# A change to a kernel

A Trainium2 kernel in raw Bass. Each change is traced through the code before it is run; then its result is given, and at the end why.

## The inputs

From the reference program:

~~~python
kernel_name = 'mk_xattn_seq_d1_seqx_r2_ee4a18'
_drawn_inputs = setup_inputs
def setup_inputs(seed: int=0):
    np.random.seed(seed)
    _w = jnp.asarray
    def _rec_inputs():
        import jax
        import jax.numpy as jnp
        _rk = jax.random.key(seed)
        x = 7.22e-05 + 1 * jax.random.normal(jax.random.fold_in(_rk, 1), (32, 512, 512), jnp.float32)
        _lenS = 512 - jax.random.randint(jax.random.fold_in(_rk, 7), (32,), 0, max(1, 512 // 4) + 1, jnp.int32)
        _lenS2 = 77 - jax.random.randint(jax.random.fold_in(_rk, 8), (32,), 0, max(1, 77 // 4) + 1, jnp.int32)
        _ctx_1024P = jax.random.normal(jax.random.fold_in(_rk, 11), (32, 16, 512), jnp.float32)
        _ctx_1024c = jax.random.dirichlet(jax.random.fold_in(_rk, 511), 0.3 * jnp.ones((16,), jnp.float32), (32, 77))
        _ctx_1024t = jnp.einsum('bsk,bkd->bsd', _ctx_1024c, _ctx_1024P)
        _ctx_1024t = _ctx_1024t * jax.lax.rsqrt(jnp.mean(jnp.square(_ctx_1024t)) + 1e-12) * 0.953939
        ctx_1024 = 4.13588e-05 + 0.999923 * (_ctx_1024t + 0.3 * jax.random.normal(jax.random.fold_in(_rk, 611), (32, 77, 512), jnp.float32))
        return (x, ctx_1024)
    x, ctx_1024 = _rec_inputs()
    def _L0_xattn_setup():
        import jax, jax.numpy as jnp
        import numpy as np
        EPS = 1e-06
        ROPE_BASE = 10000.0
        def rmsnorm(x, w):
            return x * jax.lax.rsqrt(jnp.mean(x * x, axis=-1, keepdims=True) + EPS) * w
        def rope(t, offset, head_dim):
            T = t.shape[1]
            half = head_dim // 2
            inv_freq = 1.0 / ROPE_BASE ** (jnp.arange(0, half, dtype=jnp.float32) / half)
            pos = jnp.arange(T, dtype=jnp.float32) + offset
            ang = pos[:, None] * inv_freq[None, :]
            cos = jnp.concatenate([jnp.cos(ang), jnp.cos(ang)], axis=-1)[None, :, None, :]
            sin = jnp.concatenate([jnp.sin(ang), jnp.sin(ang)], axis=-1)[None, :, None, :]
            t1, t2 = (t[..., :half], t[..., half:])
            rot = jnp.concatenate([-t2, t1], axis=-1)
            return t * cos + rot * sin
        key = jax.random.key(seed)
        ks = jax.random.split(key, 6)
        B, Td, Te, d = (4, 1024, 1024, 512)
        s = 1.0 / np.sqrt(d)
        return {'x': jax.random.normal(ks[0], (B, Td, d), jnp.float32), 'encoder_out': jax.random.normal(ks[1], (B, Te, d), jnp.float32), 'norm_w': jnp.ones((d,), jnp.float32), 'Wq': jax.random.normal(ks[2], (d, d), jnp.float32) * s, 'Wkv': jax.random.normal(ks[3], (2 * d, d), jnp.float32) * s, 'Wo': jax.random.normal(ks[4], (d, d), jnp.float32) * s, 'decoder_offset': 0}
    _L0_xattn_all = _L0_xattn_setup()
    _L0_xattn_in = {k: v for k, v in _L0_xattn_all.items() if k in ('norm_w', 'Wq', 'Wkv', 'Wo')}
    del _L0_xattn_all
    return {'x': x, 'ctx_1024': ctx_1024, 'L0_xattn_norm_w': _L0_xattn_in['norm_w'], 'L0_xattn_Wq': _L0_xattn_in['Wq'], 'L0_xattn_Wkv': _L0_xattn_in['Wkv'], 'L0_xattn_Wo': _L0_xattn_in['Wo']}
def setup_inputs(seed=0):
    import zlib
    import numpy as np
    out = dict(_drawn_inputs(seed))
    spreads = {'L0_xattn_norm_w': (1.0, 0.2)}
    factors = {}
    for name, (base, spread) in spreads.items():
        noise = np.random.default_rng([zlib.crc32(name.encode()), seed]).standard_normal(out[name].shape)
        drawn = base * np.exp(spread * noise) if base else spread * noise
        out[name] = jnp.asarray(drawn.astype(out[name].dtype))
    for name, factor in factors.items():
        out[name] = (out[name] * factor).astype(out[name].dtype)
    return out
~~~

## The kernel

This version passes the check below. Parts that the changes do not touch are left out, as marked.

~~~python
from contextlib import ExitStack
import concourse.bass as bass
from concourse import mybir
F32 = mybir.dt.float32
F16 = mybir.dt.float16
ALU = mybir.AluOpType
ACT = mybir.ActivationFunctionType
AX = mybir.AxisListType
ABSMAX = bass.bass_isa.ReduceOp.absmax
P = 128
B, T, D = 32, 512, 512
S = 77
H, HD = 16, 32
KT = D // P
TT = T // P
G = H * HD // P
J = P // HD
UNITS = B * G
NTOK = B * S
CT = (NTOK + P - 1) // P
KCHUNK = (T // S) * S
EPS = 1e-6
TINY = 1e-30
W_TOP = 64.0
H_GAIN = 64.0
Q_TOP = 0.125
Q_GAIN = Q_TOP / (W_TOP * H_GAIN)
K_TOP = 8.0
O_TOP = 256.0
STACK = 3 * HD + 2
FIRST, LAST = -3, B + 2
LOOP_FROM, LOOP_TO = 4, B - 4
LO_V = 1
SWAP = [(d + HD // 2) % HD for d in range(HD)]
C_ID, C_COSQ, C_SINQ = 0, P, P + T
C_COSK, C_SINK = P + 2 * T, P + 2 * T + S
C_END = P + 2 * T + 2 * S
def shape_constants():
# ... lines 39 to 43 left out
    feature = np.arange(P) % HD
    sign = np.where(feature < half, -1.0, 1.0).astype(np.float32)[:, None]
    column = np.arange(T)
    q_pos = (TT * (column % P) + column // P).astype(np.float32)
    q_ang = freq.astype(np.float32)[feature % half][:, None] * q_pos[None, :]
    k_ang = freq.astype(np.float32)[feature % half][:, None] * np.arange(S, dtype=np.float32)[None, :]
    c[:, C_COSQ:C_COSQ + T] = np.cos(q_ang) * np.float32(Q_GAIN)
    c[:, C_SINQ:C_SINQ + T] = np.sin(q_ang) * sign * np.float32(Q_GAIN)
    c[:, C_COSK:C_COSK + S] = np.cos(k_ang)
    c[:, C_SINK:C_SINK + S] = np.sin(k_ang) * sign
    return c
def wait_from_first(eng, sem, value):
    if not isinstance(value, int) or value > 0:
        eng.wait_ge(sem, value)
class Slot:
    def __init__(self, pair, parity, g, steady):
        self.pair, self.parity, self.g, self.steady = pair, parity, g, steady
        self.i = 2 * pair + parity
        self.s = 4 * self.i + g
    def has(self, lag):
        return self.steady or 0 <= self.s - lag < UNITS
    def batch_ok(self, ahead):
        return self.steady or 0 <= self.i + ahead < B
    def unit(self, lag):
        ahead, g = divmod(self.g - lag, G)
        return self.i + ahead, self.pair + (self.parity + ahead) // 2, (self.parity + ahead) % 2, g
    def batch(self, ahead):
        return self.i + ahead, self.pair + (self.parity + ahead) // 2, (self.parity + ahead) % 2
class Input:
    def __init__(self, nc, ctx, x, ident):
        sb = lambda name, shape, dt=F32: ctx.enter_context(nc.sbuf_tensor(name, shape, dt))
        sem = lambda name: ctx.enter_context(nc.semaphore(name))
# ... lines 76 to 92 left out
        self.h_hi = sem("h_hi")
        self.h_lo = sem("h_lo")
    def square(self, act, t):
        b, half, par, j = t.unit(-9)
        if j == 0:
            act.wait_ge(self.x_got[par], 16 * (half + 1))
        wait_from_first(act, self.squared, t.s + 9)
        wait_from_first(act, self.rstd_b, t.s + 6)
        self.nc.scalar.activation(self.junk[:, :], self.x_in[:, par, j, :], ACT.Square, scale=D ** -0.5 / H_GAIN,
                                  accum_out=self.sumsq[:, j:j + 1]).then_inc(self.squared, 1)
    def root(self, pool, t):
        b, half, par, j = t.unit(-9)
        pool.wait_ge(self.squared, t.s + 10)
        self.nc.gpsimd.tensor_tensor(self.mean_eps[:, j:j + 1], self.sumsq[:, j:j + 1], self.scaled_eps[:, :],
                                     ALU.add).then_inc(self.rstd_a, 1)
        pool.wait_ge(self.rstd_a, t.s + 10)
        wait_from_first(pool, self.normed, t.s + 6)
        self.nc.gpsimd.tensor_tensor(self.rstd[:, j:j + 1], self.mean_eps[:, j:j + 1], self.minus_half[:, :],
                                     ALU.pow).then_inc(self.rstd_b, 1)
    def normalise(self, act, t):
        b, half, par, j = t.unit(-8)
        act.wait_ge(self.rstd_b, t.s + 9)
        if j == 0:
            wait_from_first(act, self.turned, 4 * (b - 2) + 4)
        self.nc.scalar.activation(self.x_norm[:, par, j, :], self.x_in[:, par, j, :], ACT.Copy,
                                  scale=self.rstd[:, j:j + 1]).then_inc(self.normed, 1)
    def turn(self, pe, t, bank):
        b, half, par = t.batch(1)
        for j in range(TT):
            mm = self.nc.tensor.transpose(bank[:, j * P:(j + 1) * P],
                                          self.x_norm[:, par, j, t.g * P:(t.g + 1) * P], self.ident)
        mm.then_inc(self.turned, 1)
    def high(self, act, t, bank):
        b, half, par = t.batch(1)
        act.wait_ge(self.turned, t.s + 5)
        self.nc.scalar.activation(self.h_t[:, par, 0, t.g, :], bank[:, :], ACT.Copy).then_inc(self.h_hi, 1)
    def low(self, dve, t, bank):
        b, half, par = t.batch(1)
        dve.wait_ge(self.h_hi, t.s + 5)
        self.nc.vector.tensor_tensor(self.h_t[:, par, 1, t.g, :], bank[:, :], self.h_t[:, par, 0, t.g, :],
                                     ALU.subtract).then_inc(self.h_lo, 1)
def setup_block(nc, sb_keep, inp, x_ctx, norm_w, w_q, w_kv, w_o, consts_in, k_hi_dram, k_lo_dram, v_dram):
    consts, wq, wo, scales = sb_keep
    ident = consts[:, C_ID:C_ID + P]
    V, K, Q, O = range(4)
    mats = [w_kv[D:2 * D, :], w_kv[0:D, :], w_q, w_o]
    chunks = [(c, min(KCHUNK, NTOK - c)) for c in range(0, NTOK, KCHUNK)]
    k_items = [(q, m) for q in range(len(chunks)) for m in range(G)]
    NK = len(k_items)
    fill = [Slot(i // 2, i % 2, g, False) for i in range(FIRST, 0) for g in range(G)]
    CRING = 6
    BANKS, DIAGS = 3, 4
    def tokens(t):
        return min(P, NTOK - t * P)
    order = [("square", 0), ("norm", 0), ("gain", V), ("turn", "c", 0, 0), ("square", 1), ("norm", 1), ("turn", "c", 1, 0)]
    order += [("turn", "w", V, k) for k in range(KT)] + [("square", 2), ("gain", K)]
    beside = {t: [("turn", "w", K, t)] for t in range(KT)}
    for n in range(2 * KT):
        beside.setdefault(1 + n, []).append(("w_square", *divmod(n, KT)))
    beside.setdefault(CT - 7, []).append(("gain", Q))
    for k in range(KT):
        beside.setdefault(CT - 6 + k, []).append(("turn", "w", Q, k))
    beside.setdefault(CT - 4, []).append(("gain", O))
    for k in range(KT):
        beside.setdefault(CT - 2 + k // 2, []).append(("turn", "w", O, k))
    for q, (c, cols) in enumerate(chunks):
        beside.setdefault(min((c + cols + P - 1) // P, CT - 1), []).append(("table", q))
    for t in range(CT):
        if t + 3 < CT:
            order.append(("square", t + 3))
        if t + 2 < CT:
            order.append(("norm", t + 2))
        order.append(("value", t))
        if t + 2 < CT:
            order.append(("turn", "c", t + 2, 0))
        order.append(("spread", t))
        order += beside.get(t, [])
    order.append(("scales",))
    for n in range(NK):
        order.append(("key", n))
        order += [("fill", fill[f]) for f in range(n * len(fill) // (NK - G), (n + 1) * len(fill) // (NK - G)) if f < len(fill)]
    turns = [step for step in order if step[0] == "turn"]
    number = {step: z for z, step in enumerate(turns)}
    with ExitStack() as ctx:
        sb = lambda name, shape, dt=F32: ctx.enter_context(nc.sbuf_tensor(name, shape, dt))
        sem = lambda name: ctx.enter_context(nc.semaphore(name))
        ps = lambda name, shape: ctx.enter_context(nc.psum_tensor(name, shape, F32))
        w_nat = sb("w_nat", [P, 2, KT, D])
        kv_t = sb("kv_t", [P, 2, 2, KT, D], F16)
        w_col = sb("w_col", [P, KT])
        q_col = sb("q_col", [P, KT])
        c_nat = sb("c_nat", [P, CRING, D])
        c_norm = sb("c_norm", [P, 2, D])
        c_t = sb("c_t", [P, 2, KT, NTOK], F16)
        c_mean = sb("c_mean", [P, CT])
        c_floor = sb("c_floor", [P, CT])
        c_scale = sb("c_scale", [P, CT])
        c_size = sb("c_size", [P, CT])
        c_diag = sb("c_diag", [P, DIAGS, P])
        n_row = sb("n_row", [P, NTOK])
        n_sin = sb("n_sin", [P, NTOK])
        v_row = sb("v_row", [P, 2, D])
        swapped = sb("k_swapped", [P, 2, KCHUNK])
        cos_part = sb("k_cos_part", [P, 2, KCHUNK])
        sin_part = sb("k_sin_part", [P, 2, KCHUNK])
        k_rot = sb("k_rot", [P, 2, KCHUNK])
        k_part = sb("k_part", [P, 2, 2, KCHUNK], F16)
        s_junk = sb("s_junk", [P, D], F16)
        w_square = sb("w_square", [P, 2 * KT])
        ones = sb("ones", [P, P])
        tiny = sb("tiny", [P, 1])
        halves = sb("halves", [P, 2])
        tops = sb("tops", [P, 8])
        top_all = sb("top_all", [P, 8])
        w_top = sb("w_top", [P, 4])
        inv = sb("inv", [P, 4])
        gain = sb("gain", [P, 4])
        bound2 = sb("bound2", [P, 2])
        root = sb("root", [P, 2])
        bound = sb("bound", [P, 2])
        bound_inv = sb("bound_inv", [P, 2])
        k_gain = sb("k_gain", [P, 1])
        product = sb("product", [P, 2])
        tp = ps("tp", [P, BANKS, D])
        hp = ps("hp", [P, T])
        kp = ps("kp", [P, 2, D])
        vp = ps("vp", [P, 2, D])
        ident_in, const_in, col_in = sem("ident_in"), sem("const_in"), sem("col_in")
        set_ready = sem("set_ready")
        w_in = [sem(f"w_in{n}") for n in range(2)]
        c_in = [sem(f"c_in{n}") for n in range(CRING)]
        c_squared = sem("c_squared")
# ... lines 225 to 236 left out
        hi_done = sem("hi_done")
        lo_done = sem("lo_done")
        v_done = sem("v_done")
        v_copied = sem("v_copied")
        v_out = [sem(f"v_out{n}") for n in range(2)]
        row_top_in, row_top_out = sem("row_top_in"), sem("row_top_out")
        bounded2 = sem("bounded2")
        rooted = sem("rooted")
        scaled = sem("scaled")
        step_done = sem("step_done")
        sined, tabled = sem("sined"), sem("tabled")
        k_done = sem("k_done")
        k_read = sem("k_read")
        k_sin = sem("k_sin")
        k_full = sem("k_full")
        k_hi = sem("k_hi")
        k_lo = sem("k_lo")
        k_out = [sem(f"k_out{n}") for n in range(2)]
        block = ctx.enter_context(nc.Block())
        def size(n):
            return chunks[k_items[n][0]][1]
        def key_sum(eng, do, n):
            eng.wait_ge(k_read, n + 1)
            eng.wait_ge(k_sin, n + 1)
            if n >= 2:
                eng.wait_ge(k_lo, n - 1)
            if n >= 1:
                eng.wait_ge(k_full, n)
            do.tensor_tensor(k_rot[:, n % 2, 0:size(n)], cos_part[:, n % 2, 0:size(n)],
                             sin_part[:, n % 2, 0:size(n)], ALU.add).then_inc(k_full, 1)
        @block.sync
        def _(sp):
            def load_w(m):
                if m >= 2:
                    sp.wait_ge(turned, number["turn", "w", m - 2, KT - 1] + 1)
                    sp.wait_ge(w_squared, 2 * KT)
                    sp.wait_ge(gained, m - 1)
                sp.dma_start(w_nat[:, m % 2, :, :], mats[m].rearrange("(t p) d -> p t d", p=P)).then_inc(w_in[m % 2], 16)
            def load_c(t):
                n = tokens(t)
                if t >= CRING:
                    sp.wait_ge(c_normed, t - CRING + 1)
                sp.dma_start(c_nat[0:n, t % CRING, :], x_ctx[t * P:t * P + n, :]).then_inc(c_in[t % CRING], 16)
            load_c(0)
            sp.dma_start(consts[:, C_ID:C_ID + P], consts_in[:, C_ID:C_ID + P]).then_inc(ident_in, 16)
            load_w(V)
            for t in range(1, 4):
                load_c(t)
            load_w(K)
            sp.dma_start(w_col[:, :], norm_w.rearrange("(k p) -> p k", p=P), allow_slow_non_contiguous=True).then_inc(col_in, 16)
            for t in range(4, CT):
                load_c(t)
                if t == CRING:
                    sp.dma_start(consts[:, P:C_END], consts_in[:, P:C_END]).then_inc(const_in, 16)
                if t in (CT - 6, CT - 3):
                    load_w({CT - 6: Q, CT - 3: O}[t])
            for b in range(2):
                sp.dma_start(inp.x_in[:, b, :, :], inp.x_load[b]).then_inc(inp.x_got[b], 16)
            def store_keys(n):
                q, m = k_items[n]
                c, cols = chunks[q]
                rows = slice(m * P, (m + 1) * P)
                sp.wait_ge(k_hi, n + 1)
                sp.dma_start(k_hi_dram[rows, c:c + cols], k_part[:, n % 2, 0, 0:cols]).then_inc(k_out[n % 2], 16)
                sp.wait_ge(k_lo, n + 1)
                sp.dma_start(k_lo_dram[rows, c:c + cols], k_part[:, n % 2, 1, 0:cols]).then_inc(k_out[n % 2], 16)
            for step in order:
                if step[0] == "key" and step[1] >= 2:
                    store_keys(step[1] - 2)
                elif step[0] == "fill" and step[1].i == -1 and step[1].g == 0:
                    sp.wait_ge(inp.normed, TT)
                    sp.dma_start(inp.x_in[:, 0, :, :], inp.x_load[2]).then_inc(inp.x_got[0], 16)
            store_keys(NK - 2)
            store_keys(NK - 1)
            for n in range(2):
                sp.wait_ge(k_out[n], 32 * ((NK + 1 - n) // 2))
                sp.wait_ge(v_out[n], 16 * ((CT + 1 - n) // 2))
        @block.tensor
        def _(pe):
            pe.wait_ge(ident_in, 16)
            pe.wait_ge(set_ready, 6)
            for step in order:
                if step[0] == "turn":
                    z = number[step]
                    if z >= BANKS:
                        pe.wait_ge(lo_done, z - BANKS + 1)
                    _, what, m, k = step
                    if what == "w":
                        pe.wait_ge(w_in[m % 2], 16 * (m // 2 + 1))
                        for t in range(KT):
                            mm = nc.tensor.transpose(tp[:, z % BANKS, t * P:(t + 1) * P],
                                                     w_nat[:, m % 2, t, k * P:(k + 1) * P], ident)
                    else:
                        t, n = m, tokens(m)
                        pe.wait_ge(c_normed, t + 1)
                        for k in range(KT):
                            mm = nc.tensor.transpose(tp[:, z % BANKS, k * P:k * P + n],
                                                     c_norm[0:n, t % 2, k * P:(k + 1) * P], ident[0:n, 0:n])
                    mm.then_inc(turned, 1)
                elif step[0] == "spread":
                    t, n = step[1], tokens(step[1])
                    pe.wait_ge(c_diagonal, t + 1)
                    wait_from_first(pe, n_copied, t)
                    nc.tensor.matmul(hp[:, 0:n], ones[0:n, :], c_diag[0:n, t % DIAGS, 0:n],
                                     start=True, stop=True).then_inc(n_spread, 1)
                elif step[0] == "value":
                    t, rows = step[1], tokens(step[1])
                    last = max(number["turn", "c", t, 0], number["turn", "w", V, KT - 1])
                    pe.wait_ge(lo_done, last + 1)
                    if t >= 2:
                        pe.wait_ge(v_copied, t - 1)
                    for k in range(KT):
                        for h, w in ((0, 0), (0, 1), (1, 0)):
                            mm = nc.tensor.matmul(vp[0:rows, t % 2, :], c_t[:, h, k, t * P:t * P + rows],
                                                  kv_t[:, V, w, k, :], start=(k == 0 and h == 0 and w == 0),
                                                  stop=(k == KT - 1 and h == 1))
                    mm.then_inc(v_done, 1)
                elif step[0] == "key":
                    n = step[1]
                    q, m = k_items[n]
                    c, cols = chunks[q]
                    if n == 0:
                        pe.wait_ge(lo_done, len(turns))
                    if n >= 2:
                        pe.wait_ge(k_read, n - 1)
                    for k in range(KT):
                        for w, h in ((0, 0), (0, 1), (1, 0)):
                            mm = nc.tensor.matmul(kp[:, n % 2, 0:cols], kv_t[:, K, w, k, m * P:(m + 1) * P],
                                                  c_t[:, h, k, c:c + cols], start=(k == 0 and h == 0 and w == 0),
                                                  stop=(k == KT - 1 and w == 1))
                    mm.then_inc(k_done, 1)
                elif step[0] == "fill" and step[1].batch_ok(1):
                    t = step[1]
                    if t.g == 0:
                        pe.wait_ge(inp.normed, TT)
                        pe.wait_ge(n_copied, CT)
                    wait_from_first(pe, inp.h_lo, t.s + 4)
                    inp.turn(pe, t, hp)
        def item(step):
            z = number[step]
            _, what, m, k = step
            src = tp[:, z % BANKS, :]
            if what == "c":
                n = tokens(m)
                src = src.rearrange("p (k n) -> p k n", k=KT)[:, :, 0:n]
                return src, [c_t[:, part, :, m * P:m * P + n] for part in range(2)], None
            dst = [(kv_t[:, m, part, k, :] if m in (V, K) else (wq, wo)[m - Q][:, part, k, :]) for part in range(2)]
            return src, dst, (q_col[:, k:k + 1] if m == Q else gain[:, m:m + 1])
        @block.scalar
        def _(act):
            taken = []
            def square(sem, rows, src, dst, scale):
                if taken:
                    act.wait_ge(taken[-1], taken.count(taken[-1]))
                nc.scalar.activation(s_junk[0:rows, :], src, ACT.Square, scale=scale, accum_out=dst).then_inc(sem, 1)
                taken.append(sem)
            def key_high(n):
                act.wait_ge(scaled, 1)
                act.wait_ge(k_full, n + 1)
                if n >= 2:
                    act.wait_ge(k_out[n % 2], 32 * (n // 2))
                nc.scalar.activation(k_part[:, n % 2, 0, 0:size(n)], k_rot[:, n % 2, 0:size(n)], ACT.Copy,
                                     scale=k_gain[:, :]).then_inc(k_hi, 1)
            act.wait_ge(set_ready, 6)
            for step in order:
                if step[0] == "square":
                    t, n = step[1], tokens(step[1])
                    act.wait_ge(c_in[t % CRING], 16 * (t // CRING + 1))
                    square(c_squared, n, c_nat[0:n, t % CRING, :], c_mean[0:n, t:t + 1], D ** -0.5 / H_GAIN)
                elif step[0] == "turn":
                    src, dst, scale = item(step)
                    act.wait_ge(turned, number[step] + 1)
                    if step[1] == "w":
                        act.wait_ge(gained, step[2] + 1)
                    nc.scalar.activation(dst[0], src, ACT.Copy, scale=1.0 if scale is None else scale).then_inc(hi_done, 1)
                elif step[0] == "w_square":
                    _, m, t = step
                    act.wait_ge(w_in[m % 2], 16)
                    square(w_squared, P, w_nat[:, m, t, :], w_square[:, m * KT + t:m * KT + t + 1], D ** -0.5)
                elif step[0] == "spread":
                    t, n = step[1], tokens(step[1])
                    act.wait_ge(n_spread, t + 1)
                    nc.scalar.activation(n_row[:, t * P:t * P + n], hp[:, 0:n], ACT.Copy).then_inc(n_copied, 1)
                elif step[0] == "value":
                    t, rows = step[1], tokens(step[1])
                    act.wait_ge(v_done, t + 1)
# ... lines 423 to 428 left out
                    act.dma_start(v_dram[t * P:t * P + rows, :], v_row[0:rows, t % 2, :]).then_inc(v_out[t % 2], 16)
                elif step[0] == "key" and step[1] >= 1:
                    key_high(step[1] - 1)
                elif step[0] == "fill":
                    t = step[1]
                    if t.has(-9):
# ... lines 435 to 437 left out
                    if t.has(-8):
                        inp.normalise(act, t)
            key_high(NK - 1)
        @block.gpsimd
        def _(pool):
# ... lines 443 to 445 left out
            nc.gpsimd.memset(halves[:, :], 0.5).then_inc(set_ready, 1)
            nc.gpsimd.memset(c_floor[:, CT - 1:CT], 0.0).then_inc(set_ready, 1)
            pool.wait_ge(set_ready, 6)
            reduced = 0
            for step in order:
                if step[0] == "square":
                    t, n = step[1], tokens(step[1])
# ... lines 453 to 456 left out
                    nc.gpsimd.tensor_tensor(c_scale[0:n, t:t + 1], c_floor[0:n, t:t + 1], inp.minus_half[0:n, :],
                                            ALU.pow).then_inc(c_rooted, 1)
                elif step[0] == "gain":
                    m = step[1]
                    pool.wait_ge(top_in, m + 1 + (m >= Q))
                    if m == Q:
                        nc.gpsimd.partition_all_reduce(top_all[:, 4:5], tops[:, 4:5], P, ABSMAX).then_inc(top_out, 1)
                    nc.gpsimd.partition_all_reduce(top_all[:, m:m + 1], tops[:, m:m + 1], P, ABSMAX).then_inc(top_out, 1)
                elif step[0] == "scales":
                    pool.wait_ge(row_top_in, 3)
                    nc.gpsimd.partition_all_reduce(top_all[:, 5:8], tops[:, 5:8], P, ABSMAX).then_inc(row_top_out, 1)
                    pool.wait_ge(bounded2, 1)
                    nc.gpsimd.tensor_tensor(root[:, :], bound2[:, :], halves[:, :], ALU.pow).then_inc(rooted, 1)
                elif step[0] == "key":
                    n = step[1]
                    q, m = k_items[n]
# ... lines 473 to 477 left out
                    nc.gpsimd.tensor_tensor(sin_part[:, n % 2, 0:size(n)], swapped[:, n % 2, 0:size(n)],
                                            n_sin[:, c:c + cols], ALU.mult).then_inc(k_sin, 1)
                    if n % 3 < 2:
                        key_sum(pool, nc.gpsimd, n)
                elif step[0] == "fill" and step[1].has(-9):
                    inp.root(pool, step[1])
        @block.vector
        def _(dve):
            done = [0]
            def link(instruction):
                done[0] += 1
                instruction.then_inc(step_done, 1)
                dve.wait_ge(step_done, done[0])
            def key_low(n):
                dve.wait_ge(k_hi, n + 1)
                nc.vector.scalar_tensor_tensor(out=k_part[:, n % 2, 1, 0:size(n)], in0=k_rot[:, n % 2, 0:size(n)],
                                               scalar=k_gain[:, :], in1=k_part[:, n % 2, 0, 0:size(n)],
                                               op0=ALU.mult, op1=ALU.subtract).then_inc(k_lo, 1)
            nc.vector.memset(ones[:, :], 1.0).then_inc(set_ready, 1)
            dve.wait_ge(ident_in, 16)
            for step in order:
                if step[0] == "turn":
                    src, dst, scale = item(step)
                    dve.wait_ge(hi_done, number[step] + 1)
                    if scale is None:
                        nc.vector.tensor_tensor(dst[1], src, dst[0], ALU.subtract).then_inc(lo_done, 1)
                    else:
                        nc.vector.scalar_tensor_tensor(out=dst[1], in0=src, scalar=scale, in1=dst[0],
                                                       op0=ALU.mult, op1=ALU.subtract).then_inc(lo_done, 1)
                elif step[0] == "gain":
                    m = step[1]
                    if m == Q:
# ... lines 510 to 513 left out
                    nc.vector.tensor_reduce(tops[:, m:m + 1], w_nat[:, m % 2, :, :], AX.XY, ALU.max,
                                            apply_absolute_value=True).then_inc(top_in, 1)
                    dve.wait_ge(top_out, m + 1 + (m >= Q))
                    link(nc.vector.tensor_scalar(w_top[:, m:m + 1], top_all[:, m:m + 1],
                                                 top_all[:, 4:5] if m == Q else 1.0, TINY, ALU.mult, ALU.max))
                    link(nc.vector.reciprocal(inv[:, m:m + 1], w_top[:, m:m + 1]))
                    last = nc.vector.tensor_scalar(gain[:, m:m + 1], inv[:, m:m + 1], W_TOP, None, ALU.mult)
                    if m == Q:
                        link(last)
                        last = nc.vector.tensor_scalar(q_col[:, :], w_col[:, :], gain[:, m:m + 1], None, ALU.mult)
                    last.then_inc(gained, 1)
                elif step[0] == "norm":
                    t, n = step[1], tokens(step[1])
                    dve.wait_ge(c_rooted, t + 1)
                    if t >= 2:
                        dve.wait_ge(turned, number["turn", "c", t - 2, 0] + 1)
                    nc.vector.tensor_scalar(c_norm[0:n, t % 2, :], c_nat[0:n, t % CRING, :], c_scale[0:n, t:t + 1], None,
                                            ALU.mult).then_inc(c_normed, 1)
                    nc.vector.reciprocal(c_size[0:n, t:t + 1], c_scale[0:n, t:t + 1]).then_inc(c_sized, 1)
                    dve.wait_ge(c_sized, t + 1)
                    if t >= DIAGS:
                        dve.wait_ge(n_spread, t - DIAGS + 1)
                    nc.vector.tensor_scalar(c_diag[0:n, t % DIAGS, :], ident[0:n, :], c_size[0:n, t:t + 1], None,
                                            ALU.mult).then_inc(c_diagonal, 1)
                elif step[0] == "table":
                    q = step[1]
                    c, cols = chunks[q]
                    dve.wait_ge(const_in, 16)
                    dve.wait_ge(n_copied, (c + cols + P - 1) // P)
                    n_chunk, sin_chunk = (a[:, c:c + cols].rearrange("p (b s) -> p b s", s=S) for a in (n_row, n_sin))
                    cos_k, sin_k = (consts[:, col:col + S].unsqueeze(1).to_broadcast([P, cols // S, S])
                                    for col in (C_COSK, C_SINK))
                    nc.vector.tensor_tensor(sin_chunk, n_chunk, sin_k, ALU.mult).then_inc(sined, 1)
                    dve.wait_ge(sined, q + 1)
                    nc.vector.tensor_tensor(n_chunk, n_chunk, cos_k, ALU.mult).then_inc(tabled, 1)
                elif step[0] == "scales":
                    dve.wait_ge(w_squared, 2 * KT)
                    for m in (V, K):
                        nc.vector.tensor_reduce(tops[:, 5 + m:6 + m], w_square[:, m * KT:(m + 1) * KT],
                                                AX.X, ALU.max).then_inc(row_top_in, 1)
                    dve.wait_ge(c_floored, CT)
                    nc.vector.tensor_reduce(tops[:, 7:8], c_floor[:, :], AX.X, ALU.max).then_inc(row_top_in, 1)
                    dve.wait_ge(row_top_out, 1)
                    nc.vector.tensor_scalar(bound2[:, :], top_all[:, 5:7], top_all[:, 7:8], TINY,
                                            ALU.mult, ALU.max).then_inc(bounded2, 1)
                    dve.wait_ge(rooted, 1)
                    link(nc.vector.scalar_tensor_tensor(out=bound[:, :], in0=root[:, :], scalar=D * H_GAIN, in1=gain[:, 0:2],
                                                        op0=ALU.mult, op1=ALU.mult))
                    link(nc.vector.reciprocal(bound_inv[:, :], bound[:, :]))
                    nc.vector.tensor_scalar(scales[:, 1:2], bound_inv[:, V:V + 1], O_TOP, None, ALU.mult)
                    nc.vector.tensor_scalar(k_gain[:, :], bound_inv[:, K:K + 1], K_TOP, None, ALU.mult)
                    nc.vector.tensor_scalar(product[:, 0:1], w_top[:, Q:Q + 1], w_top[:, K:K + 1],
                                            HD ** -0.5 / (Q_TOP * K_TOP * W_TOP), ALU.mult, ALU.mult)
                    link(nc.vector.tensor_scalar(product[:, 1:2], w_top[:, O:O + 1], w_top[:, V:V + 1],
                                                 1.0 / (W_TOP * W_TOP * O_TOP), ALU.mult, ALU.mult))
                    nc.vector.tensor_tensor(scales[:, 0:1], product[:, 0:1], bound[:, K:K + 1], ALU.mult)
                    nc.vector.tensor_tensor(scales[:, 2:3], product[:, 1:2], bound[:, V:V + 1], ALU.mult).then_inc(scaled, 1)
                elif step[0] == "key":
                    n = step[1]
                    q, m = k_items[n]
                    c, cols = chunks[q]
                    dve.wait_ge(tabled, q + 1)
                    dve.wait_ge(k_done, n + 1)
                    if n >= 2:
                        dve.wait_ge(k_sin, n - 1)
                        dve.wait_ge(k_full, n - 1)
                    nc.vector.tensor_tensor(cos_part[:, n % 2, 0:size(n)], kp[:, n % 2, 0:size(n)],
                                            n_row[:, c:c + cols], ALU.mult)
                    nc.vector.stream_shuffle(swapped[:, n % 2, 0:size(n)], kp[:, n % 2, 0:size(n)], SWAP).then_inc(k_read, 1)
                    if n >= 1:
                        if n % 3 == 0:
                            key_sum(dve, nc.vector, n - 1)
                        key_low(n - 1)
                elif step[0] == "fill" and step[1].batch_ok(1):
                    inp.low(dve, step[1], hp)
            if NK % 3 == 0:
                key_sum(dve, nc.vector, NK - 1)
            key_low(NK - 1)
def attention_block(nc, sb_keep, inp, x, out, k_hi_dram, k_lo_dram, v_dram):
    consts, wq, wo, scales = sb_keep
    ident = consts[:, C_ID:C_ID + P]
    cos_q = consts[:, C_COSQ:C_COSQ + T]
    sin_q = consts[:, C_SINQ:C_SINQ + T]
    exp_scale, v_gain, out_scale = scales[:, 0:1], scales[:, 1:2], scales[:, 2:3]
    x_tile = x.rearrange("b (p j) d -> b j p d", j=TT)
    out_tile = out.rearrange("b (p j) d -> b j p d", j=TT)
    k_hi_heads = k_hi_dram.rearrange("(h d) (b s) -> b d h s", d=HD, s=S)
    k_lo_heads = k_lo_dram.rearrange("(h d) (b s) -> b d h s", d=HD, s=S)
    k_hi_groups = k_hi_dram.rearrange("(g j d) (b s) -> b j d g s", j=J, d=HD, s=S)
    v_batch = v_dram.rearrange("(b s) d -> b s d", s=S)
    READY = 3
    with ExitStack() as ctx:
        sb = lambda name, shape, dt=F32: ctx.enter_context(nc.sbuf_tensor(name, shape, dt))
        ps = lambda name, shape: ctx.enter_context(nc.psum_tensor(name, shape, F32))
        sem = lambda name: ctx.enter_context(nc.semaphore(name))
        h_t, h_lo = inp.h_t, inp.h_lo
        swapped = sb("swapped", [P, T])
        cos_part = sb("cos_part", [P, T])
        sin_part = sb("sin_part", [P, T])
        q_rot = sb("q_rot", [P, T])
        q_part = sb("q_part", [P, G, 2, T], F16)
        q_stack = sb("q_stack", [STACK, G, J, T], F16)
        k_stack = sb("k_stack", [STACK, 2, H, S], F16)
        k_diag = sb("k_diag", [P, 2, G, J * S], F16)
        v_sb = sb("v_sb", [S, 2, D])
        v_part = sb("v_part", [S, 2, H, 2 * HD + 1], F16)
        maxima = sb("maxima", [P, TT, J])
# ... lines 621 to 633 left out
        SPARE = 4
        def turn_bank(t):
            return o_ps[:, 0, :] if not t.steady and t.s < SPARE else a_ps[:, :]
        def max_bank(t, lag):
            return (o_ps[:, 1, :] if not t.steady and t.s - lag < SPARE else a_ps[:, :]).bitcast(F16)
# ... lines 639 to 658 left out
        def run(eng, body):
            for i in range(LOOP_FROM):
                for g in range(G):
                    body(Slot(i // 2, i % 2, g, False))
            with eng.Fori(LOOP_FROM // 2, LOOP_TO // 2) as pair:
                for parity in range(2):
                    for g in range(G):
                        body(Slot(pair, parity, g, True))
            for i in range(LOOP_TO, LAST + 1):
                for g in range(G):
                    body(Slot(i // 2, i % 2, g, False))
        @block.sync
        def _(sp):
            sp.wait_ge(zeroed, 1)
            def load_diagonal(b, par):
                for j in range(J):
                    sp.dma_start(k_diag[j * HD:(j + 1) * HD, par, :, j * S:(j + 1) * S],
                                 k_hi_groups[b, j]).then_inc(diag_got[par], 16)
            load_diagonal(0, 0)
            def settle(t):
                if t.steady:
                    sp.sem_inc(sp_passed, 1)
            def slot(t):
# ... lines 682 to 705 left out
                if g == 0 and t.batch_ok(0):
# ... lines 707 to 711 left out
                    settle(t)
                    for part, src in enumerate((k_hi_heads, k_hi_heads, k_lo_heads)):
                        sp.dma_start(k_stack[part * HD:(part + 1) * HD, par, :, :], src[b]).then_inc(k_got[par], 16)
                if g == 2 and t.batch_ok(1):
# ... lines 716 to 719 left out
                if g % 2 == 0 and t.has(2):
# ... lines 721 to 724 left out
                    for j in range(J):
                        rows = slice(j * HD, (j + 1) * HD)
                        for part, src in enumerate((0, 1, 0)):
                            sp.dma_start(q_stack[part * HD:(part + 1) * HD, h:h + 2, j, :],
                                         q_part[rows, h:h + 2, src, :]).then_inc(stacked[h // 2], 16)
# ... lines 730 to 733 left out
        def _(pe):
            def slot(t):
# ... lines 736 to 802 left out
                if t.batch_ok(1):
# ... lines 804 to 808 left out
                    if not t.steady:
                        wait_from_first(pe, h_lo, s + 4)
                    inp.turn(pe, t, turn_bank(t))
                if t.has(10):
                    b, half, par, j = t.unit(10)
# ... lines 814 to 824 left out
                if t.has(1):
                    pe.wait_ge(max_lo, s)
                    if t.batch_ok(1) and (t.steady or s >= SPARE):
                        pe.wait_ge(h_lo, s + 5)
                    elif t.has(0) and s >= SPARE:
                        pe.wait_ge(q_read, s + 1)
                    if not t.steady:
# ... lines 832 to 878 left out
        def _(pool):
# ... lines 880 to 882 left out
            def slot(t):
# ... lines 884 to 891 left out
                if t.has(0):
                    pool.wait_ge(q_read, s + 1)
                    wait_from_first(pool, q_full, s)
                    nc.gpsimd.tensor_tensor(sin_part[:, :], swapped[:, :], sin_q, ALU.mult).then_inc(q_sin, 1)
                if t.has(4):
                    pool.wait_ge(p_hi, s - 3)
# ... lines 898 to 901 left out
        def _(dve):
            nc.vector.memset(k_diag[:, :, :, :], 0.0).then_inc(zeroed, 1)
            nc.vector.tensor_copy(ident16[:, :], ident).then_inc(ready, 1)
            def slot(t):
# ... lines 906 to 911 left out
                if t.has(11):
# ... lines 913 to 915 left out
                    nc.vector.scalar_tensor_tensor(out=res[:, j, :], in0=b_ps[:, :], scalar=out_scale, in1=res[:, j, :],
                                                   op0=ALU.mult, op1=ALU.add).then_inc(added, 1)
                if t.has(6):
                    dve.wait_ge(valued, s - 5)
# ... lines 920 to 924 left out
                    nc.vector.tensor_tensor(
                        o_norm[:, :, :].rearrange("p (b q) (j c) -> p b (q j) c", b=2, c=HD), o_heads[:, :, :, 0:HD],
                        recip[:, :].rearrange("p (b n) -> p b n", b=2).unsqueeze(3).to_broadcast([P, 2, TT * J // 2, HD]),
                        ALU.mult).then_inc(o_full, 1)
                if t.has(5):
                    u = (g + 1) % 2
# ... lines 931 to 933 left out
                if t.has(0):
                    dve.wait_ge(q_done, s + 1)
                    wait_from_first(dve, q_sin, s)
                    wait_from_first(dve, q_full, s)
                    nc.vector.tensor_tensor(cos_part[:, :], a_ps[:, :], cos_q, ALU.mult)
                    nc.vector.stream_shuffle(swapped[:, :], a_ps[:, :], SWAP).then_inc(q_read, 1)
                if t.has(6):
# ... lines 941 to 955 left out
                if g == 2 and t.batch_ok(0):
                    b, half, par = t.batch(0)
                    dve.wait_ge(v_hi, b + 1)
                    nc.vector.scalar_tensor_tensor(
                        out=v_part[:, par, :, HD + 1:2 * HD + 1], in0=v_sb[:, par, :].rearrange("s (h d) -> s h d", d=HD),
                        scalar=v_gain[0:S, :], in1=v_part[:, par, :, 0:HD], op0=ALU.mult, op1=ALU.subtract).then_inc(v_lo, 1)
                if t.batch_ok(1):
                    inp.low(dve, t, turn_bank(t))
            run(dve, slot)
def cross_attention(nc, x, ctx_in, norm_w, w_q, w_kv, w_o, consts_in, out):
    with ExitStack() as ctx:
        sb = lambda name, shape, dt: ctx.enter_context(nc.sbuf_tensor(name, shape, dt))
        k_hi_dram = nc.dram_tensor("k_hi_dram", [D, NTOK], F16, kind="Internal").ap()
        k_lo_dram = nc.dram_tensor("k_lo_dram", [D, NTOK], F16, kind="Internal").ap()
        v_dram = nc.dram_tensor("v_dram", [NTOK, D], F32, kind="Internal").ap()
        keep = (
            sb("consts", [P, C_END], F32),
            sb("wq", [P, 2, KT, D], F16),
            sb("wo", [P, 2, KT, D], F16),
            sb("scales", [P, 4], F32),
        )
        inp = Input(nc, ctx, x, keep[0][:, C_ID:C_ID + P])
# ... lines 978 to 980 left out
def kernel(x, ctx_1024, L0_xattn_norm_w, L0_xattn_Wq, L0_xattn_Wkv, L0_xattn_Wo):
# ... lines 982 to 991 left out
    aps = [nc.dram_tensor(name, a.shape, mybir.dt.from_np(a.dtype), kind="ExternalInput").ap()
           for name, a in arrays.items()]
    out = nc.dram_tensor("out", (B, T, D), F32, kind="ExternalOutput").ap()
# ... lines 995 to 997 left out
~~~

## The check

Each version is built for the chip and then run in the instruction-level simulator with its race detector on. The run must end, and the outputs must be finite and agree with the reference within bounds. A version can fail by a data race, a semaphore race, a deadlock, NaN or inf, wrong values, a read of memory that it has not written, or a refusal by the build. The simulator fills memory that was never written with NaN and refuses most reads of bytes that still belong to an earlier tile. The race detector takes semaphore waits and drains, with what follows from them, as order. Queue order serves between TensorE's matmuls and transposes, except in the row-tile case below; on another engine it does not order a compute instruction's write after an earlier compute instruction's read, whatever the distance. It also counts as data races, when nothing orders them, two engines on one PSUM bank and 32-partition quadrant, reads included; two matmuls from different row tiles of one tiling mode into one bank and quadrant; and two Pool instructions in which different Q7 cores both read or both write the same 16 partitions, the cores being counted from each operand's start partition. A wait on an engine's compute instruction covers its earlier compute instructions. Most reads of SBUF or PSUM bytes last written under another tensor's name are refused, padding included.

## Change 1, to the kernel above

~~~diff
--- before.py
+++ after.py
@@ -140,6 +140,7 @@
     k_items = [(q, m) for q in range(len(chunks)) for m in range(G)]
     NK = len(k_items)
     fill = [Slot(i // 2, i % 2, g, False) for i in range(FIRST, 0) for g in range(G)]
+    LATE = 8
     CRING = 6
     BANKS, DIAGS = 3, 4
     def tokens(t):
@@ -149,12 +150,6 @@
     beside = {t: [("turn", "w", K, t)] for t in range(KT)}
     for n in range(2 * KT):
         beside.setdefault(1 + n, []).append(("w_square", *divmod(n, KT)))
-    beside.setdefault(CT - 7, []).append(("gain", Q))
-    for k in range(KT):
-        beside.setdefault(CT - 6 + k, []).append(("turn", "w", Q, k))
-    beside.setdefault(CT - 4, []).append(("gain", O))
-    for k in range(KT):
-        beside.setdefault(CT - 2 + k // 2, []).append(("turn", "w", O, k))
     for q, (c, cols) in enumerate(chunks):
         beside.setdefault(min((c + cols + P - 1) // P, CT - 1), []).append(("table", q))
     for t in range(CT):
@@ -162,15 +157,23 @@
             order.append(("square", t + 3))
         if t + 2 < CT:
             order.append(("norm", t + 2))
-        order.append(("value", t))
+        if t < CT - LATE:
+            order.append(("value", t))
         if t + 2 < CT:
             order.append(("turn", "c", t + 2, 0))
         order.append(("spread", t))
         order += beside.get(t, [])
     order.append(("scales",))
+    late = {1: [("gain", Q)], 8: [("gain", O)]}
+    for m, first in ((Q, 3), (O, 10)):
+        for k in range(KT):
+            late.setdefault(first + k, []).append(("turn", "w", m, k))
+    for n in range(LATE):
+        late.setdefault(NK - 1 - 3 * (LATE - 1 - n), []).append(("value", CT - LATE + n))
     for n in range(NK):
         order.append(("key", n))
         order += [("fill", fill[f]) for f in range(n * len(fill) // (NK - G), (n + 1) * len(fill) // (NK - G)) if f < len(fill)]
+        order += late.get(n, [])
     turns = [step for step in order if step[0] == "turn"]
     number = {step: z for z, step in enumerate(turns)}
     with ExitStack() as ctx:
@@ -288,10 +291,9 @@
                 load_c(t)
                 if t == CRING:
                     sp.dma_start(consts[:, P:C_END], consts_in[:, P:C_END]).then_inc(const_in, 16)
-                if t in (CT - 6, CT - 3):
-                    load_w({CT - 6: Q, CT - 3: O}[t])
-            for b in range(2):
+            for b, m in enumerate((Q, O)):
                 sp.dma_start(inp.x_in[:, b, :, :], inp.x_load[b]).then_inc(inp.x_got[b], 16)
+                load_w(m)
             def store_keys(n):
                 q, m = k_items[n]
                 c, cols = chunks[q]
@@ -356,7 +358,7 @@
                     q, m = k_items[n]
                     c, cols = chunks[q]
                     if n == 0:
-                        pe.wait_ge(lo_done, len(turns))
+                        pe.wait_ge(lo_done, number["turn", "c", CT - 1, 0] + 1)
                     if n >= 2:
                         pe.wait_ge(k_read, n - 1)
                     for k in range(KT):
~~~

### Trace

1. The hunks in order.
   - Hunk 1 adds `LATE = 8`, a Python constant.
   - Hunk 2 removes ("gain", Q), ("gain", O) and the Q and O weight turns from `beside`.
   - Hunk 3 limits in-loop ("value", t) to t < CT - LATE. It builds `late`, which places gain Q, gain O, their turns and eight values after given key steps. It touches `order`, `number`, and the positions of uses of `tp`, `vp`, `w_nat`, `tops`, `top_all`, `w_top`, `gain`.
   - Hunk 4 moves `load_w(Q)` and `load_w(O)` on the SP queue behind the x loads.
   - Hunk 5 changes PE's wait before key 0 from all turns to the last context turn.

2. Sizes. NTOK = 32·77 = 2464, CT = 20, and the last tile holds 32 tokens. KCHUNK = 6·77 = 462, so there are six chunks (five of 462, one of 154) and NK = 24. `late` has gain Q at n=1, turns Q at 3..6, gain O at 8 and turns O at 10..13. Values 12..19 sit at 2, 5, 8, ..., 23. Every key index is below 24, so every late step is emitted. No step is dropped or doubled: values 0..11 stay in the loop.

3. Hunk 4: can the weight loads block for ever? `load_w(Q)` waits for `turned` through V's last turn, `w_squared` 8 and `gained` 1. `load_w(O)` waits for K's last turn and `gained` 2. Turns K are in `beside` 0..3, w_squares in `beside` 1..8, and gains V and K are in the head of `order`. All come from other engines, and none depends on a later SP step. The x loads sit before or between them and carry no wait here. SP then reaches `store_keys`. No cycle.

4. Hunk 4 again: is `w_nat` overwritten while still read? Slot 0 (V) is read by the turns, the squares and the gain reduce, and the three waits cover all three. Slot 1 (K) likewise, with `gained` 2. The same waits travel with the function, so that is ordered.

5. Hunk 5: key 0 reads `c_t` and `kv_t[:, K]`. Context turn 19 is issued at t = 17, after the K turns at t ≤ 3. `lo_done` is incremented by DVE in the order of `number`, so reaching the last context turn's number plus 1 covers all context and K parts. The Q and O turns write `wq` and `wo`, which keys do not read. The old count `len(turns)` would have hung here, because those turns now follow key 0; the new one does not.

6. Late turns on `tp`: PE waits `lo_done` z - 2 before reusing a bank of three. ACT waits `turned` and `gained` m+1, and DVE waits `hi_done`. Trip n = 3: ACT has finished `key_high(2)`, whose `k_full` 3 comes from DVE's `key_sum(2)` in key 3 (3 % 3 == 0). DVE's `key_low(2)` then waits `k_hi` 3. ACT does not need the Q turn before `key_high(2)`, so no cycle appears.

7. Late gain Q at n = 1: DVE reduces `tops`, Pool waits `top_in` 4 (m + 1 + 1), reduces, and DVE waits `top_out` 4. Pool arrives after its key 1, which needs `k_read` 2 and `k_sin` 2; DVE's key 1 has already given `k_read`. Part of the DVE code for m == Q is left out. On the printed counts the pair meets.

8. Late values: value 12 at n = 2 waits `v_copied` 11. ACT's copies run in the same order, and `vp` alternates by t % 2. The final SP wait on `v_out` still counts 10 per slot. ACT's value body is partly left out. No fault shows in the printed lines.

9. The gains moved past ("scales",). Does any step between the old and new place read what a gain writes? A gain writes `tops[m]`, `top_all[m]`, `w_top[:, m]`, `inv`, `gain[:, m]`, and for Q also `tops[:, 4:5]`, `top_all[:, 4:5]` and `q_col`. The DVE scales branch reads `gain[:, 0:2]` (V and K), which is written by then. It also holds `nc.vector.tensor_scalar(product[:, 0:1], w_top[:, Q:Q + 1], w_top[:, K:K + 1], ...)` and `w_top[:, O:O + 1]` in the next product.

10. Who writes `w_top` columns 2 and 3? The only printed writer is `link(nc.vector.tensor_scalar(w_top[:, m:m + 1], ...))` in the gain branch. DVE walks `order` in sequence: norms, gains V and K, tables, then scales, then key 0, key 1, gain Q, ..., key 8, gain O. So when scales issues, columns 2 and 3 of `w_top` have never been written. Before the change, gains Q and O stood at `beside` 13 and 16, ahead of scales; that order was the protection, and it has gone.

11. Could an initialisation cover it? `set_ready` counts 6: `ones`, `halves`, `c_floor` and three in left-out Pool lines. Constants needing a fill and not printed as filled are `tiny`, `scaled_eps` and `minus_half`, which is three. Nothing printed sets `w_top`. `w_top` is a fresh [P, 4] tensor in the setup block.

12. Is scales reached? It waits `w_squared` 8, `c_floored` 20, `row_top_out` and `rooted`, none of which involves gain Q or O. So the two product instructions run on every schedule, with an unwritten operand. `product` would be NaN and spread to `scales[:, 0:1]` (exp_scale) and `scales[:, 2:3]` (out_scale), both used by every batch. Nothing recomputes them after gains Q and O.

13. Is there an earlier race? The later write of `w_top[:, Q]` follows the read by the `link` wait on `product[:, 1:2]`, which covers the earlier DVE read. For column O, that same link covers its own read. No race precedes the bad read.

14. Weighing: loads, turn ring, key 0's wait and late values hold on the printed lines. The certain fault is scales reading `w_top` columns Q and O before any write, which should be met on every schedule at the first product. The forecast is a read of never-written memory; the NaN it would yield in both scale factors is the consequence.

Verdict before the run: it reads memory that it has not written, or goes out of bounds (chance of passing: 3 in 100).

### Result

The version read memory that it had not written, or went out of bounds.

~~~text
RuntimeError: Attempt to read data for sbuf tensor w_top (id: 46) accessed memory that's uninitialized
~~~

## Trying a fix

Steps 9 to 12 found this: the message names `w_top`, whose columns Q and O the scales branch reads before gains Q and O. The two products and their scale columns must follow gain O, while `k_gain` and the `scaled` increment stay early for `key_high(0)`, which precedes both late gains.

~~~diff
--- before.py
+++ after.py
@@ -525,4 +525,11 @@
                         last = nc.vector.tensor_scalar(q_col[:, :], w_col[:, :], gain[:, m:m + 1], None, ALU.mult)
                     last.then_inc(gained, 1)
+                    if m == O:
+                        nc.vector.tensor_scalar(product[:, 0:1], w_top[:, Q:Q + 1], w_top[:, K:K + 1],
+                                                HD ** -0.5 / (Q_TOP * K_TOP * W_TOP), ALU.mult, ALU.mult)
+                        link(nc.vector.tensor_scalar(product[:, 1:2], w_top[:, O:O + 1], w_top[:, V:V + 1],
+                                                     1.0 / (W_TOP * W_TOP * O_TOP), ALU.mult, ALU.mult))
+                        nc.vector.tensor_tensor(scales[:, 0:1], product[:, 0:1], bound[:, K:K + 1], ALU.mult)
+                        nc.vector.tensor_tensor(scales[:, 2:3], product[:, 1:2], bound[:, V:V + 1], ALU.mult)
                 elif step[0] == "norm":
                     t, n = step[1], tokens(step[1])
@@ -564,11 +571,5 @@
                     link(nc.vector.reciprocal(bound_inv[:, :], bound[:, :]))
                     nc.vector.tensor_scalar(scales[:, 1:2], bound_inv[:, V:V + 1], O_TOP, None, ALU.mult)
-                    nc.vector.tensor_scalar(k_gain[:, :], bound_inv[:, K:K + 1], K_TOP, None, ALU.mult)
-                    nc.vector.tensor_scalar(product[:, 0:1], w_top[:, Q:Q + 1], w_top[:, K:K + 1],
-                                            HD ** -0.5 / (Q_TOP * K_TOP * W_TOP), ALU.mult, ALU.mult)
-                    link(nc.vector.tensor_scalar(product[:, 1:2], w_top[:, O:O + 1], w_top[:, V:V + 1],
-                                                 1.0 / (W_TOP * W_TOP * O_TOP), ALU.mult, ALU.mult))
-                    nc.vector.tensor_tensor(scales[:, 0:1], product[:, 0:1], bound[:, K:K + 1], ALU.mult)
-                    nc.vector.tensor_tensor(scales[:, 2:3], product[:, 1:2], bound[:, V:V + 1], ALU.mult).then_inc(scaled, 1)
+                    nc.vector.tensor_scalar(k_gain[:, :], bound_inv[:, K:K + 1], K_TOP, None, ALU.mult).then_inc(scaled, 1)
                 elif step[0] == "key":
                     n = step[1]
~~~

Gain O comes after scales and gain Q, so every `w_top` column and `bound` is written and linked when the products read them. `scaled` still reaches 1 and now covers `k_gain`; the later scale columns are ordered by the remaining key steps. `step_done` counts its links in issue order. The remaining risk is a fault in the left-out lines for gain Q or the value copies, which the first one hid. Chance of passing: 85 in 100.

The patched version passed the check.

The run confirms that the patched version passes the check; it was not run on a chip. The patch cures the fault: both products now read `w_top` columns that are already written. It adds no wait and keeps every moved step of change 1. The try's text puts both products after gain O, which is stricter than needed: the first product and `scales[:, 0:1]` read only columns Q and K of `w_top` and could have followed gain Q; only the second product and `scales[:, 2:3]` need gain O. The risk that the forecast saw in left-out lines did not show in this check.

## Why change 1 failed

The deciding rule, that unwritten memory may as a rule not be read, is the check's. In the original kernel the same lines were protected by their place in `order`, with the `link` wait after each write of `w_top`: the gains stood at `beside` 13 (`CT - 7`) and 16 (`CT - 4`), before scales. A chip would be harmed too, by the code: `exp_scale` and `out_scale` would come from leftover bytes and are never recomputed. Not run on a chip.

The trace in hindsight. The forecast was right, by the right cause. Steps 9 and 10 decided it, listing what a gain writes and finding scales ahead of both gains; step 12 showed that the read is met on every schedule.

Recounted: CT 20, last tile 32, NK 24, late values at 2, 5, ..., 23, old gains at 13 and 16.

Step 11 rested on a guess about the left-out memsets; the message settles that no fill covered the column read. Steps 7 and 8 leaned on partly left-out bodies. The patched version keeps the late gains, turns, values, loads and the new key 0 wait, so those doubts are settled for the check, not for a chip.

To carry over. When steps of a shared order list are moved later, list every tensor column they write and find each reader between the old and the new place, including one that needs only part of its inputs early. If such a reader is split, check which half must carry its semaphore increment.
